# Final layernorm: inverse standard deviation moved from the Pool engine to Scalar and Vector, with the end of the Scalar program reworked

A Trainium2 kernel in raw Bass, reviewed for correctness before it was run.

## The reference

~~~python
import numpy as np
import jax
import jax.numpy as jnp
def _softmax(x, axis=-1):
    return jax.nn.softmax(x, axis=axis)
def _gelu(x):
    return jax.nn.gelu(x, approximate=True)
def _silu(x):
    return jax.nn.silu(x)
def _sigmoid(x):
    return jax.nn.sigmoid(x)
def _layernorm(x, axis=-1, eps=1e-05):
    m = jnp.mean(x, axis=axis, keepdims=True)
    v = jnp.var(x, axis=axis, keepdims=True)
    return (x - m) / jnp.sqrt(v + eps)
def _scatter_add(tgt, idx, src, axis=0):
    return tgt.at[idx].add(src)
def _segment_sum(src, seg, n):
    return jax.ops.segment_sum(src, seg, n)
kernel_name = 'mk_seq_postln_d1_jaxref_r4_1978d0'
def setup_inputs(seed: int=0):
    np.random.seed(seed)
    _w = jnp.asarray
    def _L0_attn_setup():
        import jax, jax.numpy as jnp
        import numpy as np
        import math
        B, S, DM, H = (4, 1024, 256, 16)
        HD = DM // H
        key = jax.random.key(seed)
        ks = jax.random.split(key, 5)
        def xavier(k, shape):
            bound = math.sqrt(6.0 / (shape[0] + shape[1]))
            return jax.random.uniform(k, shape, jnp.float32, -bound, bound)
        return {'x': jax.random.normal(ks[0], (B, S, DM), jnp.float32), 'Wq': xavier(ks[1], (DM, DM)), 'Wk': xavier(ks[2], (DM, DM)), 'Wv': xavier(ks[3], (DM, DM)), 'Wfc': xavier(ks[4], (DM, DM))}
    _L0_attn_in = _L0_attn_setup()
    def _L0_ffn_setup():
        import jax, jax.numpy as jnp
        import numpy as np
        from jax import lax
        B, S, H = (2, 256, 256)
        I = 128
        E = 32
        TOP_K = 4
        N_GROUP = 4
        TOPK_GROUP = 2
        SCALE = 2.5
        N_SHARED = 2
        SH_I = I * N_SHARED
        def _route(tokens, router_weight, router_bias):
            logits = tokens.astype(jnp.float32) @ router_weight.astype(jnp.float32).T
            scores = jax.nn.sigmoid(logits)
            sfc = scores + router_bias[None, :]
            T = tokens.shape[0]
            grp = sfc.reshape(T, N_GROUP, E // N_GROUP)
            group_scores = lax.top_k(grp, 2)[0].sum(-1)
            _, gidx = lax.top_k(group_scores, TOPK_GROUP)
            gmask = jax.nn.one_hot(gidx, N_GROUP, dtype=sfc.dtype).sum(1)
            smask = jnp.broadcast_to(gmask[:, :, None], (T, N_GROUP, E // N_GROUP)).reshape(T, E)
            tmp = jnp.where(smask > 0, sfc, 0.0)
            _, topk_idx = lax.top_k(tmp, TOP_K)
            topk_w = jnp.take_along_axis(scores, topk_idx, axis=1)
            topk_w = topk_w / (topk_w.sum(-1, keepdims=True) + 1e-20)
            topk_w = topk_w * SCALE
            return (topk_idx, topk_w)
        key = jax.random.key(seed)
        ks = jax.random.split(key, 10)
        std = 0.02
        return {'hidden_states': jax.random.normal(ks[0], (B, S, H), jnp.float32), 'router_weight': jax.random.normal(ks[1], (E, H), jnp.float32) * std, 'router_bias': jnp.zeros((E,), jnp.float32), 'gate_w': jax.random.normal(ks[2], (E, I, H), jnp.float32) * std, 'up_w': jax.random.normal(ks[3], (E, I, H), jnp.float32) * std, 'down_w': jax.random.normal(ks[4], (E, H, I), jnp.float32) * std, 'shared_gate_w': jax.random.normal(ks[5], (SH_I, H), jnp.float32) * std, 'shared_up_w': jax.random.normal(ks[6], (SH_I, H), jnp.float32) * std, 'shared_down_w': jax.random.normal(ks[7], (H, SH_I), jnp.float32) * std}
    _L0_ffn_in = _L0_ffn_setup()
    _d = {'L0_attn_x': _L0_attn_in['x'], 'L0_attn_Wq': _L0_attn_in['Wq'], 'L0_attn_Wk': _L0_attn_in['Wk'], 'L0_attn_Wv': _L0_attn_in['Wv'], 'L0_attn_Wfc': _L0_attn_in['Wfc'], 'L0_ffn_router_weight': _L0_ffn_in['router_weight'], 'L0_ffn_router_bias': _L0_ffn_in['router_bias'], 'L0_ffn_gate_w': _L0_ffn_in['gate_w'], 'L0_ffn_up_w': _L0_ffn_in['up_w'], 'L0_ffn_down_w': _L0_ffn_in['down_w'], 'L0_ffn_shared_gate_w': _L0_ffn_in['shared_gate_w'], 'L0_ffn_shared_up_w': _L0_ffn_in['shared_up_w'], 'L0_ffn_shared_down_w': _L0_ffn_in['shared_down_w']}
    _x0 = _d['L0_attn_x']
    _d['L0_attn_x'] = jax.random.normal(jax.random.fold_in(jax.random.key(seed), 1), (4, 1024, 256), dtype=_x0.dtype)
    del _x0
    return _d
def reference(L0_attn_x, L0_attn_Wq, L0_attn_Wk, L0_attn_Wv, L0_attn_Wfc, L0_ffn_router_weight, L0_ffn_router_bias, L0_ffn_gate_w, L0_ffn_up_w, L0_ffn_down_w, L0_ffn_shared_gate_w, L0_ffn_shared_up_w, L0_ffn_shared_down_w):
    def _L0_attn_ref(x, Wq, Wk, Wv, Wfc):
        import jax, jax.numpy as jnp
        import numpy as np
        import math
        B, S, DM, H = (4, 1024, 256, 16)
        HD = DM // H
        b, s, dm = x.shape
        h, hd = (H, dm // H)
        Q = (x @ Wq.T).reshape(b, s, h, hd)
        K = (x @ Wk.T).reshape(b, s, h, hd)
        V = (x @ Wv.T).reshape(b, s, h, hd)
        scores = jnp.einsum('bshd,bstd->bsht', Q, K) / math.sqrt(hd)
        attn = jax.nn.softmax(scores, axis=-1)
        out = jnp.einsum('bsht,bstd->bshd', attn, V).reshape(b, s, dm)
        return out @ Wfc.T
    def _L0_ffn_ref(hidden_states, router_weight, router_bias, gate_w, up_w, down_w, shared_gate_w, shared_up_w, shared_down_w):
        import jax, jax.numpy as jnp
        import numpy as np
        from jax import lax
        B, S, H = (2, 256, 256)
        I = 128
        E = 32
        TOP_K = 4
        N_GROUP = 4
        TOPK_GROUP = 2
        SCALE = 2.5
        N_SHARED = 2
        SH_I = I * N_SHARED
        def _route(tokens, router_weight, router_bias):
            logits = tokens.astype(jnp.float32) @ router_weight.astype(jnp.float32).T
            scores = jax.nn.sigmoid(logits)
            sfc = scores + router_bias[None, :]
            T = tokens.shape[0]
            grp = sfc.reshape(T, N_GROUP, E // N_GROUP)
            group_scores = lax.top_k(grp, 2)[0].sum(-1)
            _, gidx = lax.top_k(group_scores, TOPK_GROUP)
            gmask = jax.nn.one_hot(gidx, N_GROUP, dtype=sfc.dtype).sum(1)
            smask = jnp.broadcast_to(gmask[:, :, None], (T, N_GROUP, E // N_GROUP)).reshape(T, E)
            tmp = jnp.where(smask > 0, sfc, 0.0)
            _, topk_idx = lax.top_k(tmp, TOP_K)
            topk_w = jnp.take_along_axis(scores, topk_idx, axis=1)
            topk_w = topk_w / (topk_w.sum(-1, keepdims=True) + 1e-20)
            topk_w = topk_w * SCALE
            return (topk_idx, topk_w)
        tokens = hidden_states.reshape(-1, H)
        topk_idx, topk_w = _route(tokens, router_weight, router_bias)
        gate_vals = jax.nn.silu(jnp.einsum('th,eih->tei', tokens, gate_w))
        up_vals = jnp.einsum('th,eih->tei', tokens, up_w)
        hidden_vals = gate_vals * up_vals
        expert_out = jnp.einsum('tei,ehi->teh', hidden_vals, down_w)
        sel = jnp.take_along_axis(expert_out, topk_idx[:, :, None], axis=1)
        mixed = (sel * topk_w[:, :, None].astype(sel.dtype)).sum(1)
        mixed = mixed.reshape(hidden_states.shape)
        sg = jax.nn.silu(jnp.einsum('bsh,ih->bsi', hidden_states, shared_gate_w))
        su = jnp.einsum('bsh,ih->bsi', hidden_states, shared_up_w)
        shared = jnp.einsum('bsi,hi->bsh', sg * su, shared_down_w)
        return mixed + shared
    x = L0_attn_x
    x = _layernorm(x + _L0_attn_ref(x, L0_attn_Wq, L0_attn_Wk, L0_attn_Wv, L0_attn_Wfc), axis=-1)
    x = _layernorm(x + _L0_ffn_ref(x, L0_ffn_router_weight, L0_ffn_router_bias, L0_ffn_gate_w, L0_ffn_up_w, L0_ffn_down_w, L0_ffn_shared_gate_w, L0_ffn_shared_up_w, L0_ffn_shared_down_w), axis=-1)
    return x
_drawn_inputs = setup_inputs
def setup_inputs(seed=0):
    import zlib
    import numpy as np
    out = dict(_drawn_inputs(seed))
    spreads = {'L0_ffn_router_bias': (0.0, 0.51)}
    factors = {'L0_ffn_router_weight': 4.564,
     'L0_ffn_gate_w': 3.824,
     'L0_ffn_up_w': 3.778,
     'L0_ffn_down_w': 3.778,
     'L0_ffn_shared_gate_w': 3.405,
     'L0_ffn_shared_up_w': 3.363,
     'L0_ffn_shared_down_w': 3.368}
    for name, (base, spread) in spreads.items():
        noise = np.random.default_rng([zlib.crc32(name.encode()), seed]).standard_normal(out[name].shape)
        drawn = base * np.exp(spread * noise) if base else spread * noise
        out[name] = jnp.asarray(drawn.astype(out[name].dtype))
    for name, factor in factors.items():
        out[name] = (out[name] * factor).astype(out[name].dtype)
    return out
~~~

## The kernel before

This version passed the check below.

Parts that the change does not touch are left out, as marked.

~~~python
from contextlib import ExitStack
import concourse.bass as bass
from concourse import mybir
F32 = mybir.dt.float32
BF16 = mybir.dt.bfloat16
U32 = mybir.dt.uint32
I32 = mybir.dt.int32
ALU = mybir.AluOpType
ACT = mybir.ActivationFunctionType
AX = mybir.AxisListType.X
P = 128
NTOK, DM = 4096, 256
NT = NTOK // P
KC = DM // P
NH = 16
HD = DM // NH
NE, EI = 32, 128
TOPK, NGROUP = 4, 4
GSZ = NE // NGROUP
SHI = 256
SCALE = 2.5
EPS = 1e-5
CT = 512
CH = NTOK // CT
TPC = CT // P
SLOT = 8
GRP = CT // SLOT
QB, KB = 2, 4
HALF = 2
SUP = GRP // 4 // HALF
FIRST_CHUNKS = 4
FIRST_TILES = FIRST_CHUNKS * TPC
CLASSES = FIRST_CHUNKS + 2
VE = CLASSES * NE
GATE_BANKS = ((6, 7), (0, 1))
VALUE_BANKS = OUT_BANKS = (4, 5)
LOGITS_BANK = 3
COUNT_BANKS = (4, 4, 4, 7, 4, 4, 4, 5)
DOWN_BANKS = ((5, 4), (5, 4), (5, 4), (5, 4), (5, 4))
X1T = 4
DOWN_AT_ONCE = 5
SUM_BANKS = {4: 6, 5: 0, 6: 2, 7: 4}
ROW = DM + 8
ID, WT = DM, DM + 1
QUAD = 4
MAXTILES = NTOK * TOPK // P + NE - 1
EBITS = 5
assert NE == 1 << EBITS
SLOTS = 2 * P
PADS = SLOTS + SLOTS // QUAD
REGION = NTOK + P
XROWS = NE * REGION + P + QUAD * P
PAD_PARTS = 4
assert CH == 8
NOWHERE = 1 << 18
# ... lines 56 to 59 left out
SUM_LAG = 3
SUM_GROUPS = FIRST_TILES
SUM_START = SUM_GROUPS + 1
for _t in range(FIRST_TILES):
    assert SUM_START - _t + SUM_LAG <= groups_behind(_t // TPC)
LATE_GROUPS = groups_behind(FIRST_CHUNKS)
COUNTED_FROM = SUM_START + SUM_LAG + 2
# ... lines 67 to 69 left out
def build(nc, xT, x, wqkv, wfc, wr, rbias, wsgu, wsd, wgu, wd, out):
    xs = nc.dram_tensor("expert_rows", [XROWS, ROW], F32).ap()
    z = nc.dram_tensor("pick_rows", [TOPK * NTOK, DM], F32).ap()
    q_slots = nc.dram_tensor("q_slots", [CH, SLOT, DM, GRP], F32).ap()
    k_slots = nc.dram_tensor("k_slots", [CH, SLOT, DM, GRP], F32).ap()
    v_slots = nc.dram_tensor("v_slots", [CH, SLOT, DM, GRP], F32).ap()
    o_slots = nc.dram_tensor("o_slots", [CH, SLOT, DM, GRP], F32).ap()
    with ExitStack() as ctx:
        def sb(name, shape, dt=F32):
            return ctx.enter_context(nc.sbuf_tensor(name, shape, dt))
        def bank(name):
            return ctx.enter_context(nc.psum_tensor(name, [P, 512], F32))
        def sem(name):
            return ctx.enter_context(nc.semaphore(name))
# ... lines 84 to 106 left out
        slot_col = sb("slot_col", [P, 2])
        neg_half = sb("neg_half", [P, TPC])
        pad_rows = sb("pad_rows", [P, ROW])
        outid = sb("outid", [P, TPC, TOPK])
# ... lines 111 to 120 left out
        PT = over(wgu_sb, 14336, HALF, 512)
        O_sb = over(wgu_sb, 15360, HD * GRP)
        xT_sb = [over(wd_sb, i * 1024, KC, CT) for i in range(2)]
        QT = over(wd_sb, 2048, KC, CT)
        KT = over(wd_sb, 3072, KC, CT)
        VT = over(wd_sb, 4096, KC, CT)
        OT = [over(wd_sb, 5120 + i * 1024, KC, CT) for i in range(2)]
        WD_EARLY, GU_EARLY = 5120 // DM, 6144 // (KC * 2 * EI)
        x_sb = [over(prod, i * 1024, TPC, DM) for i in range(2)]
        res = over(prod, 2048, TPC, DM)
        x1T_sb = [over(wd_sb, 7168, KC, CT)] + [over(prod, 3072 + i * 1024, KC, CT) for i in range(X1T - 1)]
        WD_LAST = 7168 // DM
        silu_first = sb("silu_first", [P, 1])
        hsT = [sb(f"hsT{i}", [P, 2, CT]) for i in range(2)]
        hsT_last = wqkv_sb.rearrange("p k c -> p (k c)")[:, 0:2 * CT].rearrange("p (k c) -> p k c", k=2)
        def hs_of(b):
            return hsT[b % 2] if b < DOWN_AT_ONCE + 2 else hsT_last
        smax = sb("smax", [P, HALF, 4 * SUP])
        psum_row = sb("psum_row", [P, HALF, 4 * SUP])
        prec = sb("prec", [P, HALF, 4 * SUP])
        stats = sb("stats", [P, TPC, 6])
        mvt = sb("mvt", [P, TPC, 2])
        vepst = sb("vepst", [P, TPC])
        rstdt = sb("rstdt", [P, TPC])
        nmeant = sb("nmeant", [P, TPC])
        sx = sb("sx", [P, NT * DM])
        def x1_of(b):
            return over(sx, b * TPC * DM, TPC, DM)
        stage = sb("stage", [P, TPC, TOPK, ROW])
        eneg = sb("eneg", [P, TPC * NE])
        eneg1 = sb("eneg1", [P, TPC * NE])
        sig = sb("sig", [P, TPC, NE])
        sfc = sb("sfc", [P, TPC * NE])
        gtop = sb("gtop", [P, TPC * NGROUP, 8])
        gscore = sb("gscore", [P, TPC, NGROUP])
        beats = sb("beats", [P, TPC, NGROUP, NGROUP])
        ties = sb("ties", [P, TPC, NGROUP, NGROUP])
        grank = sb("grank", [P, TPC * NGROUP])
        masked = sb("masked", [P, TPC * NE])
        best = sb("best", [P, TPC, 8])
        bidx = sb("bidx", [P, TPC, 8], U32)
        onehot = sb("onehot", [P, TPC, TOPK, NE], BF16)
        wsel = sb("wsel", [P, TPC, TOPK, NE])
        w4 = sb("w4", [P, TPC, TOPK])
        wsum = sb("wsum", [P, TPC])
        wsum1 = sb("wsum1", [P, TPC])
        wrec = sb("wrec", [P, TPC])
        idw = sb("idw", [P, TPC, TOPK, 2])
        ranks_sb = sb("ranks_sb", [P, TPC + 1, NE])
        rank = sb("rank", [P, TPC, TOPK])
        pos = [sb(f"pos{i}", [P, TPC, TOPK], U32) for i in range(2)]
        late = wsel.rearrange("p t k e -> p (t k e)")
        dstats = [over(late, g * TPC * 6, TPC, 6) for g in range(CH)]
        dmv = [over(late, 192 + g * TPC * 2, TPC, 2) for g in range(CH)]
        dveps = [over(late, 256 + g * TPC, TPC) for g in range(CH)]
        drstd = [over(late, 288 + g * TPC, TPC) for g in range(CH)]
        dnm = [over(late, 320 + g * TPC, TPC) for g in range(CH)]
        cums = sb("cums", [P, CLASSES - 1, NE])
        region_e = sb("region_e", [P, NE])
        behind_u = over(prod, 0, VE).bitcast(U32)
        whole_u = over(prod, VE, VE).bitcast(U32)
        whole = over(prod, 2 * VE, VE + NE)
        ends = over(prod, 3 * VE + NE, NE)
        first_row = over(prod, 3 * VE + 2 * NE, VE + NE)
        lens = over(prod, 4 * VE + 3 * NE, VE)
        tend = over(prod, 5 * VE + 3 * NE, VE)
        past = over(prod, 6 * VE + 3 * NE, 2, VE)
        pend = over(prod, 8 * VE + 3 * NE, 2, VE)
        assert 10 * VE + 3 * NE <= 2048
        jump = over(wfc_sb.rearrange("p k c -> p (k c)"), 0, VE)
        ones_v = over(wfc_sb.rearrange("p k c -> p (k c)"), VE, VE)
        slot_e = sb("slot_e", [P, 2])
        slot_u = sb("slot_u", [P, 2], U32)
        slot_m = sb("slot_m", [P, 2], U32)
        slot_first = sb("slot_first", [P, 2])
        slot_base = sb("slot_base", [P, 2])
        slot_row = sb("slot_row", [P, 4])
        tab = sb("tab", [1, PADS + 8], I32)
        pack = [sb(f"pack{i}", [1, SLOTS // QUAD]) for i in range(2)]
        packed = sb("packed", [1, SLOTS // QUAD], U32)
        before = sb("before", [1, SLOTS // QUAD], U32)
        quadf = sb("quadf", [P, 1], U32)
        ids_last = sb("ids_last", [P, 2], U32)
        ids = [sb(f"ids{i}", [P, 2], U32) for i in range(2)]
        meta = [sb(f"meta{i}", [P, 2, 2]) for i in range(2)]
        kept = [sb(f"kept{i}", [P, 2, 2]) for i in range(2)]
        xtT = [over(prod, i * 2 * DM, 2 * KC * P) for i in range(2)]
        y_sb = [over(prod, (4 + 2 * i) * DM, 2, DM) for i in range(2)]
        xt = [over(prod, 8 * DM + i * 2 * ROW, 2, ROW) for i in range(2)]
        y_last = over(prod, 8 * DM, 2, DM)
        cth = [over(prod, 8 * DM + 4 * ROW + i * 2 * P, 2 * P) for i in range(2)]
        hT = [over(prod, 8 * DM + 4 * ROW + (4 + 2 * i) * P, 2 * P) for i in range(2)]
        ws = [over(prod, 8 * DM + 4 * ROW + 8 * P + i * 2 * KC * 2 * EI, 2, KC * 2 * EI) for i in range(2)]
        early_z = wsgu_sb.rearrange("p k c -> p (k c)")
        early_sum = wqkv_sb.rearrange("p k c -> p (k c)")[:, 2 * CT:2 * CT + 2 * DM]
        zt = {g: over(wgu_sb, (g - 5) * TPC * TOPK * DM, TPC * TOPK, DM).rearrange("p (t k) c -> p t k c", k=TOPK)
              for g in range(FIRST_CHUNKS + 1, CH)}
        zt[FIRST_CHUNKS] = over(stage.rearrange("p t k r -> p (t k r)"), 0, TPC * TOPK, DM)\
            .rearrange("p (t k) c -> p t k c", k=TOPK)
        banks = [bank(f"bank{i}") for i in range(8)]
        tr_ps = banks[4]
        SEMS = """xT_loaded0 xT_loaded1 x_loaded0 x_loaded1 qkv_w small_w big_w consts pads cast zeros bits masks
        q_wr k_wr v_wr o_wr q_rd k_rd v_rd o_rd
        proj_ready evac s_ready smax qk_shift exp_ready p_sum p_rec p_norm pT ptx_ready o_ready o_copied
        y_ready res_ready st mvs veps_ready rstd_ready nmean_ready x1_ready
        x1T_ps x1T_copied logits_ready eneg_ready gu_ready th_ready gth_ready hs_ready sd_ready sx_ready
        route onehot_ready idw_ready staged rank_ready rk pos_ready scat0 scat1 scat2 scat3
        b tabT tab_ready
        xt0 xt1 cX_ps cX_copied cmeta kept ws_ready ids_ready cgu_ps cth_ready ch_ready cy_ps cy_copied
        yscat0 yscat1
        e_free e_z e_half e_sum
        d_a d_ps dst_ready dmv_ready dveps_ready drstd_ready dnm_ready o2_ready stored""".split()
        S = {name: sem(name) for name in SEMS}
        xT_loaded = [S["xT_loaded0"], S["xT_loaded1"]]
        x_loaded = [S["x_loaded0"], S["x_loaded1"]]
        scattered = [S[f"scat{i}"] for i in range(TPC)]
        xt_loaded = [S["xt0"], S["xt1"]]
        y_scattered = [S["yscat0"], S["yscat1"]]
        z_loaded = {g: [sem(f"z_loaded{g}_{t}") for t in range(TPC)] for g in range(FIRST_CHUNKS, CH)}
        NSMALL = 5 * 16
        NCONST = 13
        NBIG = 6
        QUADS = PADS
        block = ctx.enter_context(nc.Block())
        def sum_of(g, t):
            return banks[SUM_BANKS[g] + t // 2][:, (t % 2) * DM:(t % 2 + 1) * DM]
        def wait_apart(eng, semaphore, value):
            goal = value if isinstance(value, int) else eng.snap(eng.to_reg(value))
            eng.wait_ge(S["consts"], NCONST)
            eng.wait_ge(semaphore, goal)
        def n_quads(eng):
            eng.wait_ge(S["tab_ready"], 1)
            return eng.value_load(tab[0:1, QUADS:QUADS + 1], min_val=NTOK * TOPK // P // QUAD - COUNTED_FROM,
                                  max_val=(MAXTILES + QUAD - 1) // QUAD - COUNTED_FROM) + COUNTED_FROM
        def quad_experts(eng, quad):
            return eng.value_load(tab[0:1, bass.ds(quad + SLOTS, 1)], min_val=0, max_val=NE ** (QUAD + 2) - 1)
        def expert(word, slot):
            return (word // NE ** slot) % NE
        def slot_rows(dram, n):
            return dram[n].rearrange("t r g -> r t g")
        @block.sync
        def _(sp):
            def load_xT(n):
                if n >= 2:
                    sp.wait_ge(S["proj_ready"], 6 * (n - 1))
                sp.dma_start(xT_sb[n % 2][:, :, :], xT[n * P:(n + 1) * P, :].rearrange("p (k t) -> p k t", k=KC))\
                    .then_inc(xT_loaded[n % 2], 16)
            def load_x(n):
                if n >= 2:
                    sp.wait_ge(S["res_ready"], 2 * (n - 1))
                sp.dma_start(x_sb[n % 2][:, :, :],
                             x[n * CT:(n + 1) * CT, :].rearrange("(k p) c -> p k c", p=P))\
                    .then_inc(x_loaded[n % 2], 16)
            def write_slots(dram, tensor, n, done, landed):
                sp.wait_ge(S["evac"], 6 * n + done)
                for hh in range(KC):
                    sp.dma_start(slot_rows(dram, n)[hh * P:(hh + 1) * P],
                                 tensor[:, hh, :].rearrange("p (t g) -> p t g", t=SLOT))\
                        .then_inc(landed, 16)
            def write_q(n):
                write_slots(q_slots, QT, n, 2, S["q_wr"])
# ... lines 282 to 448 left out
            sp.wait_ge(S["pads"], 16 * (QUAD + PAD_PARTS))
            def load_rows(pair, par, first):
                rows = [sp.value_load(tab[0:1, bass.ds(pair * QUAD + 2 * par + j, 1)], min_val=0, max_val=XROWS - P)
                        for j in range(2)]
                if not first:
                    sp.wait_ge(S["cX_ps"], 2 * pair + par - 1)
                    sp.wait_ge(S["cmeta"], 2 * pair + par - 1)
# ... lines 456 to 475 left out
        def _(pool):
# ... lines 477 to 480 left out
            pool.memset(ones_b[:, :], 1.0).then_inc(S["consts"], 1)
            pool.memset(neg_half[:, :], -0.5).then_inc(S["consts"], 1)
            pool.memset(pad_rows[:, :], 0.0).then_inc(S["consts"], 1)
            pool.iota(iota_e[:, :], [[1, NE]], base=0, channel_multiplier=0,
# ... lines 485 to 502 left out
            assert NCONST == 13
            def invert(b):
                pool.wait_ge(S["veps_ready"], b + 1)
                pool.tensor_tensor(rstdt[:, :], vepst[:, :], neg_half[:, :], ALU.pow).then_inc(S["rstd_ready"], 1)
            def scatter_rows(e, first, last):
                pool.wait_ge(S["pos_ready"], e + 1)
                for n in range(first, last):
                    i, k = n // TOPK, n % TOPK
                    pool.wait_ge(S["staged"], TPC * e + i + 1)
                    pool.indirect_dma_start(
                        xs, bass.IndirectOffsetOnAxis(ap=pos[e % 2][:, i, k:k + 1], axis=0),
                        stage[:, i, k, :], None, bounds_check=XROWS - 1,
                        oob_is_err=False).then_inc(scattered[i], 16)
            invert(0)
            invert(1)
            scatter_rows(0, 0, 5)
            invert(2)
            scatter_rows(0, 5, 16)
            scatter_rows(1, 0, 7)
            invert(3)
            scatter_rows(1, 7, 16)
            scatter_rows(2, 0, 9)
            invert(4)
            scatter_rows(2, 9, 16)
            scatter_rows(3, 0, 9)
            invert(5)
            scatter_rows(3, 9, 16)
            scatter_rows(4, 0, 10)
            invert(6)
            scatter_rows(4, 10, 16)
            scatter_rows(5, 0, 10)
            invert(7)
            scatter_rows(5, 10, 16)
            scatter_rows(6, 0, 16)
            scatter_rows(7, 0, 16)
            quads = n_quads(pool)
            def scatter_y(pair, par, index, rows):
                wait_apart(pool, S["ids_ready"], pair * 2 + par + 1)
                wait_apart(pool, S["cy_copied"], pair * 2 + par + 1)
                for j in range(2):
                    pool.indirect_dma_start(
                        z, bass.IndirectOffsetOnAxis(ap=index[:, j:j + 1], axis=0),
                        rows[:, j, :], None, bounds_check=TOPK * NTOK - 1,
                        oob_is_err=False).then_inc(y_scattered[par], 16)
            with pool.Fori(0, quads - 1) as quad:
                scatter_y(quad, 0, ids[0], y_sb[0])
                scatter_y(quad, 1, ids[1], y_sb[1])
            scatter_y(quads - 1, 0, ids[0], y_sb[0])
            scatter_y(quads - 1, 1, ids_last, y_last)
            def invert_sums(g, step, first, last):
                pool.wait_ge(S["dveps_ready"], step + 1)
                pool.tensor_tensor(drstd[g][:, first:last], dveps[g][:, first:last], neg_half[:, first:last],
                                   ALU.pow).then_inc(S["drstd_ready"], 1)
            for g in range(CH - 1):
                invert_sums(g, g, 0, TPC)
            invert_sums(CH - 1, CH - 1, 0, 2)
            invert_sums(CH - 1, CH, 2, TPC)
        def quads_with_ends(eng, quads, body, beside=None):
            body(0, 0, False, True)
            body(0, 1, True, True)
            with eng.Fori(1, quads - (SUM_START if beside else 1)) as quad:
                body(quad, 0, True, True)
                body(quad, 1, True, True)
            if beside:
                with eng.Fori(0, SUM_GROUPS) as tile:
                    quad = eng.snap(eng.to_reg(quads - SUM_START + tile))
                    body(quad, 0, True, True)
                    beside(quad, tile, 0)
                    body(quad, 1, True, True)
                    beside(quad, tile, 1)
            body(quads - 1, 0, True, True)
            body(quads - 1, 1, True, False)
        @block.scalar
        def _(act):
            act.wait_ge(S["consts"], NCONST)
            for i in range(QUAD):
                act.dma_start(xs[NE * REGION + (i + 1) * P:NE * REGION + (i + 2) * P, :], pad_rows[:, :])\
                    .then_inc(S["pads"], 16)
            def exponents(p, hf):
                act.wait_ge(S["qk_shift"], 2 * p + hf + 1)
                act.activation(expd[:, hf, :], soft[:, hf, :], ACT.Exp, scale=HD ** -0.5)\
                    .then_inc(S["exp_ready"], 1)
            def stage_rows(e, tiles):
                act.wait_ge(S["x1_ready"], TPC * (e + 1))
                act.wait_ge(S["idw_ready"], 2 * e + 2)
                for i in tiles:
                    if e:
                        act.wait_ge(scattered[i], 16 * TOPK * e)
                    act.activation(stage[:, i, :, 0:DM],
                                   x1_of(e)[:, i, :].unsqueeze(1).broadcast_to([P, TOPK, DM]), ACT.Copy)
                    act.activation(stage[:, i, :, ID:ID + 2], idw[:, i, :, :], ACT.Copy).then_inc(S["staged"], 1)
            def evacuate(a, j):
                act.wait_ge(S["proj_ready"], 6 * a + j + 1)
                if a and j % 2 == 0:
                    act.wait_ge(S[("q_wr", "k_wr", "v_wr")[j // 2]], (64 if j == 4 else 32) * a)
                if j < 4:
                    act.activation((QT, KT)[j // 2][:, j % 2, :], banks[j % 2][:, :], ACT.Copy)\
                        .then_inc(S["evac"], 1)
                else:
                    act.activation(VT[:, j - 4, :].rearrange("p (s q g) -> p s q g", s=SLOT, q=4),
                                   banks[j % 2][:, :].rearrange("p (q s g) -> p s q g", s=SLOT, q=4),
                                   ACT.Copy).then_inc(S["evac"], 1)
            def copy_o(p, hf):
                act.wait_ge(S["o_ready"], 2 * p + hf + 1)
                if p:
                    act.wait_ge(S["o_wr"], 16 * p)
# ... lines 609 to 831 left out
            tanh_of(7, 1)
            act.activation(silu_first[:, :], neg_half[:, 0:1], ACT.Silu)
            quads = n_quads(act)
            def copy_xT(n, par):
# ... lines 836 to 841 left out
                act.wait_ge(S["kept"], n + 1)
                if old is not None:
                    act.wait_ge(y_scattered[par], old)
                to = y_last if final else y_sb[par]
                for j in range(2):
                    last = act.activation(to[:, j, :], banks[6 + par][:, j * DM:(j + 1) * DM], ACT.Copy,
                                          scale=kept[par][:, j, 1:2])
                last.then_inc(S["cy_copied"], 1)
            def keep_meta(n, par):
                act.wait_ge(S["cmeta"], n + 1)
                if not (isinstance(n, int) and n < 2):
                    act.wait_ge(S["ids_ready"], n - 1)
                    act.wait_ge(S["cy_copied"], n - 1)
                act.activation(kept[par][:, :, :], meta[par][:, :, :], ACT.Copy).then_inc(S["kept"], 1)
            def pairs(quad, par, has_prev, has_next):
                n = quad * 2 + par
                keep_meta(n, par)
                if has_next:
                    copy_xT(n + 1, 1 - par)
                act.wait_ge(S["cgu_ps"], n + 1)
                act.activation(cth[par][:, :], banks[par][:, 0:2 * P], ACT.Silu)\
                    .then_inc(S["cth_ready"], 1)
                if has_prev:
                    first = isinstance(n, int) and n < 3
                    copy_y(n - 1, 1 - par, None if first else (quad * 32 if par else quad * 32 - 32))
            def load_early(quad, tile, par):
                if par:
                    return
                act.wait_ge(S["e_free"], tile + 1)
                for i in range(2):
                    act.wait_ge(y_scattered[i], quad * 32 - 32 * SUM_LAG)
                act.dma_start(early_z[:, :], z.rearrange("(n k) c -> n (k c)", k=TOPK)[bass.ds(tile * P, P), :])\
                    .then_inc(S["e_z"], 16)
            copy_xT(0, 0)
            quads_with_ends(act, quads, pairs, load_early)
            act.wait_ge(S["cX_ps"], quads * 2 - 1)
            copy_y(quads * 2 - 1, 1, None, True)
            def finish(g, step, first, last):
                act.wait_ge(S["dnm_ready"], step + 1)
                for t in range(first, last):
                    at = (g * TPC + t) * DM
                    row = sx[:, at:at + DM] if g < FIRST_CHUNKS else sum_of(g, t)
                    done = act.activation(sx[:, at:at + DM], row, ACT.Identity, bias=dnm[g][:, t:t + 1],
                                          scale=drstd[g][:, t:t + 1])
                done.then_inc(S["o2_ready"], 1)
                act.wait_ge(S["o2_ready"], step + 1)
                at = g * CT
                act.dma_start(out[at + first * P:at + last * P, :].rearrange("(t p) c -> p t c", p=P),
                              x1_of(g)[:, first:last, :]).then_inc(S["stored"], 16)
            for g in range(CH - 1):
                finish(g, g, 0, TPC)
            finish(CH - 1, CH - 1, 0, 2)
            finish(CH - 1, CH, 2, TPC)
            act.wait_ge(S["stored"], 16 * (CH + 1))
        @block.tensor
        def _(pe):
            pe.wait_ge(S["qkv_w"], 16)
            def mm(dst, lhsT, rhs, k, n):
                return pe.matmul(dst, lhsT, rhs, start=(k == 0), stop=(k == n - 1))
            q_cols = Q2.rearrange("p (m g) -> p m g", g=GRP)
            k_cols = K2.rearrange("p (m g) -> p m g", g=GRP)
            v_cols = V2.rearrange("p (m g) -> p m g", g=GRP)
            def project(a, j):
                pe.wait_ge(xT_loaded[a % 2], 16 * (a // 2 + 1))
                if 6 * a + j >= 2:
                    pe.wait_ge(S["evac"], 6 * a + j - 1)
                for k in range(KC):
                    last = mm(banks[j % 2][:, :], wqkv_sb[:, k, j * P:(j + 1) * P], xT_sb[a % 2][:, k, :], k, KC)
                last.then_inc(S["proj_ready"], 1)
            def score(p, hf):
                pe.wait_ge(S["q_rd"], 32 * (p + 1))
                pe.wait_ge(S["k_rd"], 128 * (p + 1))
                for i in range(SUP):
                    for c in range(4):
                        g = c * 2 * SUP + hf * SUP + i
                        last = mm(banks[2 + hf][32 * c:32 * (c + 1), i * 64:(i + 1) * 64],
                                  q_cols[:, :, g], k_cols[:, :, g], 0, 1)
                last.then_inc(S["s_ready"], 1)
            def weigh(p, hf):
                pe.wait_ge(S["v_rd"], 64 * (p + 1))
                pe.wait_ge(S["ptx_ready"], 4 * p + 2 * (hf + 1))
                for i in range(SUP):
                    for tb in range(2):
                        for half in range(2):
                            q = 2 * half + tb
                            at = 4 * i + 2 * tb + half
                            last = mm(banks[VALUE_BANKS[hf]][32 * q:32 * (q + 1), i * 64:(i + 1) * 64],
                                      PTx[:, hf, at, :],
                                      v_cols[:, :, q * 2 * SUP + hf * SUP + i], 0, 1)
                last.then_inc(S["o_ready"], 1)
            def out_project(b, pair):
                pe.wait_ge(S["o_rd"], 32 * (b + 1))
                for i in (2 * pair, 2 * pair + 1):
                    for k in range(KC):
                        last = mm(banks[OUT_BANKS[pair]][:, (i % 2) * DM:(i % 2 + 1) * DM],
                                  OT[b % 2][:, k, i * P:(i + 1) * P], wfc_sb[:, k, :], k, KC)
                last.then_inc(S["y_ready"], 1)
            def turn(b, k):
                pe.wait_ge(S["x1_ready"], TPC * (b + 1))
                for i in range(TPC):
                    last = pe.transpose(banks[2 + k][:, i * P:(i + 1) * P], x1_of(b)[:, i, k * P:(k + 1) * P],
                                        ident[:, :])
                last.then_inc(S["x1T_ps"], 1)
# ... lines 945 to 1285 left out
            def sum_rows(g):
                for t in range(TPC):
                    pe.wait_ge(S["d_a"], TPC * (g - FIRST_CHUNKS) + t + 1)
                    at = (g * TPC + t) * DM
                    pe.matmul(sum_of(g, t), ident[:, :], sx[:, at:at + DM], start=(g < DOWN_AT_ONCE), stop=False)
                    for k in range(2):
                        last = pe.matmul(sum_of(g, t), ident[:, :], zt[g][:, t, k, :], start=False,
                                         stop=(k == 1 and (g < DOWN_AT_ONCE or t % 2 == 1)))
                    last.then_inc(S["d_ps"], 1)
            sum_down(5)
            pe.wait_ge(S["cy_copied"], quads * 2)
# ... lines 1297 to 1303 left out
        def _(dve):
# ... lines 1305 to 1352 left out
            def weights(p, hf):
                dve.wait_ge(S["exp_ready"], 2 * p + hf + 1)
                dve.tensor_reduce(psum_row[:, hf, :], parts(expd, hf), AX, ALU.add).then_inc(S["p_sum"], 1)
                dve.wait_ge(S["p_sum"], 2 * p + hf + 1)
                dve.reciprocal(prec[:, hf, :], psum_row[:, hf, :]).then_inc(S["p_rec"], 1)
                dve.wait_ge(S["p_rec"], 2 * p + hf + 1)
                dve.tensor_tensor(parts(soft, hf), parts(expd, hf), spread(prec, hf), ALU.mult)\
# ... lines 1360 to 1395 left out
            def route(b, part):
# ... lines 1397 to 1402 left out
                if part == 0:
                    dve.wait_ge(S["eneg_ready"], b + 1)
                    at(dve.tensor_scalar(eneg1[:, :], eneg[:, :], 1.0, None, ALU.add))
                    after()
                    at(dve.reciprocal(sig[:, :, :].rearrange("p t e -> p (t e)"), eneg1[:, :]))
                    after()
                    at(dve.tensor_tensor(sfc[:, :].rearrange("p (t e) -> p t e", e=NE), sig[:, :, :],
# ... lines 1410 to 1449 left out
                else:
# ... lines 1451 to 1459 left out
                    after()
                    at(dve.reciprocal(wrec[:, :], wsum1[:, :]))
                    after()
                    if b:
# ... lines 1464 to 1690 left out
            def pairs(quad, par, has_prev, has_next, more=True, beside=None):
# ... lines 1692 to 1698 left out
                    .then_inc(S["ch_ready"], 1)
                if has_prev:
                    first = isinstance(n, int) and n < 3
                    label_rows(n - 1, 1 - par, None if first else (quad * 32 if par else quad * 32 - 32))
                if beside:
                    beside()
                if more:
                    found = find_weights(quad + 1, 2 * par)
                    dve.wait_ge(S["cgu_ps"], n + 1)
                    copy_weights(par, found)
            def sum_halves(tile):
                dve.wait_ge(S["e_z"], tile * 16 + 16)
                if not isinstance(tile, int):
                    dve.wait_ge(S["e_sum"], tile)
                dve.tensor_tensor(early_sum[:, :], early_z[:, 0:2 * DM], early_z[:, 2 * DM:], ALU.add)\
                    .then_inc(S["e_free"], 1)
            def sum_row(tile):
                dve.wait_ge(S["e_free"], tile + 2)
                dve.tensor_tensor(early_sum[:, 0:DM], early_sum[:, 0:DM], early_sum[:, DM:], ALU.add)\
                    .then_inc(S["e_half"], 1)
                dve.wait_ge(S["e_half"], tile + 1)
                dve.tensor_tensor(sx[:, bass.ds(tile * DM, DM)], sx[:, bass.ds(tile * DM, DM)], early_sum[:, 0:DM],
                                  ALU.add).then_inc(S["e_sum"], 1)
            dve.memset(slot_first[:, :], 0.0).then_inc(S["e_free"], 1)
            copy_meta(0, 0, 0)
            dve.wait_ge(S["big_w"], 16 * NBIG)
            copy_weights(0, find_weights(0, 0))
            copy_weights(1, find_weights(0, 2))
            pairs(0, 0, False, True)
            pairs(0, 1, True, True)
            with dve.Fori(1, quads - SUM_START) as quad:
                pairs(quad, 0, True, True)
                pairs(quad, 1, True, True)
            first = dve.snap(dve.to_reg(quads - SUM_START))
            pairs(first, 0, True, True)
            pairs(first, 1, True, True, beside=lambda: sum_halves(0))
            with dve.Fori(1, SUM_GROUPS) as tile:
                quad = dve.snap(dve.to_reg(quads - SUM_START + tile))
                pairs(quad, 0, True, True, beside=lambda: sum_row(tile - 1))
                pairs(quad, 1, True, True, beside=lambda: sum_halves(tile))
            pairs(quads - 1, 0, True, True, False, lambda: sum_row(SUM_GROUPS - 1))
            pairs(quads - 1, 1, True, False, False)
            label_rows(quads * 2 - 1, 1, None, True)
            def add_picks(g, tiles):
                for t in tiles:
                    dve.wait_ge(z_loaded[g][t], 16)
                    dve.tensor_tensor(zt[g][:, t, 0:2, :], zt[g][:, t, 0:2, :], zt[g][:, t, 2:4, :], ALU.add)\
                        .then_inc(S["d_a"], 1)
            def scale_mean(g, step, first, last):
                dve.wait_ge(S["drstd_ready"], step + 1)
                dve.scalar_tensor_tensor(out=dnm[g][:, first:last], in0=dmv[g][:, first:last, 0], scalar=-1.0,
                                         in1=drstd[g][:, first:last], op0=ALU.mult, op1=ALU.mult)\
                    .then_inc(S["dnm_ready"], 1)
            def moments(g, first, last):
                for t in range(first, last):
                    if g < FIRST_CHUNKS:
                        at = (g * TPC + t) * DM
                        row = sx[:, at:at + DM]
                    else:
                        dve.wait_ge(S["d_ps"], TPC * (g - FIRST_CHUNKS) + 2 * (t // 2) + 2)
                        row = sum_of(g, t)
                    dve.bn_stats(dstats[g][:, t, :], row).then_inc(S["dst_ready"], 1)
                for t in range(first, last):
                    dve.wait_ge(S["dst_ready"], TPC * g + t + 1)
                    dve.bn_aggr(dmv[g][:, t, :], dstats[g][:, t, :]).then_inc(S["dmv_ready"], 1)
                dve.wait_ge(S["dmv_ready"], TPC * g + last)
                dve.tensor_scalar(dveps[g][:, first:last], dmv[g][:, first:last, 1], EPS, None, ALU.add)\
                    .then_inc(S["dveps_ready"], 1)
            dve.wait_ge(S["e_sum"], FIRST_TILES)
            moments(0, 0, TPC)
            moments(1, 0, TPC)
            add_picks(4, range(TPC))
            moments(2, 0, TPC)
            scale_mean(0, 0, 0, TPC)
            moments(3, 0, TPC)
            scale_mean(1, 1, 0, TPC)
            scale_mean(2, 2, 0, TPC)
            add_picks(5, (0, 1))
            scale_mean(3, 3, 0, TPC)
            moments(4, 0, TPC)
            add_picks(5, (2, 3))
            scale_mean(4, 4, 0, TPC)
            add_picks(6, (0, 1))
            moments(5, 0, TPC)
            add_picks(6, (2, 3))
            add_picks(7, (0, 1))
            scale_mean(5, 5, 0, TPC)
            moments(6, 0, TPC)
            add_picks(7, (2, 3))
            moments(7, 0, 2)
            scale_mean(6, 6, 0, TPC)
            moments(7, 2, TPC)
            scale_mean(7, 7, 0, 2)
            scale_mean(7, 8, 2, TPC)
ROUTE = 39
RK = 3
BSTEPS = 22
def kernel(L0_attn_x, L0_attn_Wq, L0_attn_Wk, L0_attn_Wv, L0_attn_Wfc, L0_ffn_router_weight,
           L0_ffn_router_bias, L0_ffn_gate_w, L0_ffn_up_w, L0_ffn_down_w, L0_ffn_shared_gate_w,
# ... lines 1798 to 1825 left out
    for name, a in ins.items():
        a = np.ascontiguousarray(a)
        arrays[f"in_{name}"] = a
        args.append(nc.dram_tensor(f"in_{name}", a.shape, mybir.dt.from_np(a.dtype), kind="ExternalInput").ap())
    args.append(nc.dram_tensor("out_0", (NTOK, DM), F32, kind="ExternalOutput").ap())
# ... lines 1831 to 1834 left out
~~~

## The change

The closing layernorm got its inverse standard deviation from a Pool `pow` with exponent -0.5. The change computes it as a ScalarE `Sqrt` into a new `dstd` view, followed by a VectorE `reciprocal` at the head of `scale_mean`. The roots are issued up to two groups ahead of the `finish` that uses them, so the statistics of later groups overlap the scaling and storing of earlier ones. The Scalar program now ends once its last output store is issued.

~~~diff
--- before.py
+++ after.py
@@ -172,8 +172,9 @@
         late = wsel.rearrange("p t k e -> p (t k e)")
         dstats = [over(late, g * TPC * 6, TPC, 6) for g in range(CH)]
         dmv = [over(late, 192 + g * TPC * 2, TPC, 2) for g in range(CH)]
         dveps = [over(late, 256 + g * TPC, TPC) for g in range(CH)]
+        dstd = [over(late, 352 + g * TPC, TPC) for g in range(CH)]
         drstd = [over(late, 288 + g * TPC, TPC) for g in range(CH)]
         dnm = [over(late, 320 + g * TPC, TPC) for g in range(CH)]
         cums = sb("cums", [P, CLASSES - 1, NE])
         region_e = sb("region_e", [P, NE])
@@ -228,9 +229,9 @@
         b tabT tab_ready
         xt0 xt1 cX_ps cX_copied cmeta kept ws_ready ids_ready cgu_ps cth_ready ch_ready cy_ps cy_copied
         yscat0 yscat1
         e_free e_z e_half e_sum
-        d_a d_ps dst_ready dmv_ready dveps_ready drstd_ready dnm_ready o2_ready stored""".split()
+        d_a d_ps dst_ready dmv_ready dveps_ready dstd_ready drstd_ready dnm_ready o2_ready stored""".split()
         S = {name: sem(name) for name in SEMS}
         xT_loaded = [S["xT_loaded0"], S["xT_loaded1"]]
         x_loaded = [S["x_loaded0"], S["x_loaded1"]]
         scattered = [S[f"scat{i}"] for i in range(TPC)]
@@ -548,16 +549,8 @@
                 scatter_y(quad, 0, ids[0], y_sb[0])
                 scatter_y(quad, 1, ids[1], y_sb[1])
             scatter_y(quads - 1, 0, ids[0], y_sb[0])
             scatter_y(quads - 1, 1, ids_last, y_last)
-            def invert_sums(g, step, first, last):
-                pool.wait_ge(S["dveps_ready"], step + 1)
-                pool.tensor_tensor(drstd[g][:, first:last], dveps[g][:, first:last], neg_half[:, first:last],
-                                   ALU.pow).then_inc(S["drstd_ready"], 1)
-            for g in range(CH - 1):
-                invert_sums(g, g, 0, TPC)
-            invert_sums(CH - 1, CH - 1, 0, 2)
-            invert_sums(CH - 1, CH, 2, TPC)
         def quads_with_ends(eng, quads, body, beside=None):
             body(0, 0, False, True)
             body(0, 1, True, True)
             with eng.Fori(1, quads - (SUM_START if beside else 1)) as quad:
@@ -887,13 +880,23 @@
                 act.wait_ge(S["o2_ready"], step + 1)
                 at = g * CT
                 act.dma_start(out[at + first * P:at + last * P, :].rearrange("(t p) c -> p t c", p=P),
                               x1_of(g)[:, first:last, :]).then_inc(S["stored"], 16)
-            for g in range(CH - 1):
+            def root(g, step, first, last):
+                act.wait_ge(S["dveps_ready"], step + 1)
+                act.activation(dstd[g][:, first:last], dveps[g][:, first:last], ACT.Sqrt)\
+                    .then_inc(S["dstd_ready"], 1)
+            root(0, 0, 0, TPC)
+            root(1, 1, 0, TPC)
+            for g in range(CH - 3):
                 finish(g, g, 0, TPC)
+                root(g + 2, g + 2, 0, TPC)
+            finish(CH - 3, CH - 3, 0, TPC)
+            root(CH - 1, CH - 1, 0, 2)
+            finish(CH - 2, CH - 2, 0, TPC)
+            root(CH - 1, CH, 2, TPC)
             finish(CH - 1, CH - 1, 0, 2)
             finish(CH - 1, CH, 2, TPC)
-            act.wait_ge(S["stored"], 16 * (CH + 1))
         @block.tensor
         def _(pe):
             pe.wait_ge(S["qkv_w"], 16)
             def mm(dst, lhsT, rhs, k, n):
@@ -1744,8 +1747,10 @@
                     dve.wait_ge(z_loaded[g][t], 16)
                     dve.tensor_tensor(zt[g][:, t, 0:2, :], zt[g][:, t, 0:2, :], zt[g][:, t, 2:4, :], ALU.add)\
                         .then_inc(S["d_a"], 1)
             def scale_mean(g, step, first, last):
+                dve.wait_ge(S["dstd_ready"], step + 1)
+                dve.reciprocal(drstd[g][:, first:last], dstd[g][:, first:last]).then_inc(S["drstd_ready"], 1)
                 dve.wait_ge(S["drstd_ready"], step + 1)
                 dve.scalar_tensor_tensor(out=dnm[g][:, first:last], in0=dmv[g][:, first:last, 0], scalar=-1.0,
                                          in1=drstd[g][:, first:last], op0=ALU.mult, op1=ALU.mult)\
                     .then_inc(S["dnm_ready"], 1)
~~~

## The check

The check is the build for the chip, then a run in the instruction-level simulator with its race detector on. The run must end, and the outputs must be finite and agree with the reference within bounds. The ways it can end:

A. it passes
B. a data race: two accesses to the same memory (SBUF, PSUM or DRAM) that nothing orders, a PSUM bank conflict among them
C. a semaphore race: a wait that different increments can meet, or an increment or clear that is not ordered with a wait and can change what the wait sees
D. deadlock or hang: instructions wait on each other for ever, whether the build finds the cycle, the simulator stops, or the run times out
E. NaN or inf turns up in an output or on the way
F. wrong values: finite, but they differ from the reference by more than the check allows
G. a read of memory that was never written or still holds another tile's data, or an access out of bounds
H. the build refuses the kernel: no space, an operand or instruction that the hardware rules do not allow, or a check of the builder such as low-precision accumulation
I. the chip stops the program with an error

## The review, before the run

**Deadlock (most new ordering).** ACT now runs root 0, root 1, finish 0, root 2, finish 1, …, finish 4, root 6, finish 5, root step 7, finish 6, root step 8, finish steps 7 and 8. The DVE order is unchanged, but each `scale_mean` now waits on ACT. Walking the two together:
- `scale_mean(0)` needs `dstd_ready` 1. Root 0 needs only `dveps_ready` 1, from `moments(0)`.
- `scale_mean(2)` needs root 2. That sits behind finish 0 (`dnm_ready` 1, already given) and needs `dveps_ready` 3 from `moments(2)`.
- `scale_mean(3)` needs root 3, behind finish 1 (`dnm_ready` 2). `moments(3)` is done.
- `scale_mean(4)` needs root 4, behind finish 2. `scale_mean(5)` needs root 5, behind finish 3. `moments(4)` and `moments(5)` come earlier in each case.
- `scale_mean(6)` needs root 6, behind finish 4 (`dnm_ready` 5). `moments(6)` has given `dveps_ready` 7.
- `scale_mean(7, 7, 0, 2)` needs root step 7, behind finish 5 (`dnm_ready` 6). `dveps_ready` 8 comes from `moments(7, 0, 2)`.
- `scale_mean(7, 8, 2, TPC)` needs root step 8, behind finish 6 (`dnm_ready` 7). `dveps_ready` 9 is already given.

No cycle appears. The sums of groups 4 to 7 use bank pairs 6/7, 0/1, 2/3 and 4/5. PE therefore need not wait for a `finish` to free a bank of an earlier sum.

**Counts.** There are nine `dveps_ready`, nine `dstd_ready`, nine `drstd_ready` and nine `dnm_ready` increments, in step order. Each semaphore has one producing engine, and each wait is `step + 1`. The removed Pool code was the other producer of `drstd_ready` in this tail, so nothing is counted twice.

**Space.** `late` holds 4·4·32 = 512 words. `dnm` ends at 320 + 32 = 352, and `dstd` takes 352 to 384. It overlaps no other view and stays inside `wsel`. Old `wsel` accesses appear to belong to DVE routing. ACT writes `dstd` only after `dveps_ready`, which comes from much later DVE work. Pool's old write of `drstd` rested on the same ordering.

**Data ordering.**
- `dveps` goes from DVE to ACT through `dveps_ready`.
- `dstd` goes from ACT to DVE through `dstd_ready`.
- `drstd` is read by the next DVE instruction only after `dve.wait_ge(S["drstd_ready"], step + 1)`. That closes the same-engine read-after-write.
- ACT reads `drstd` and `dnm` after `dnm_ready`, which follows that wait.
- In group 7, columns 0:2 and 2:4 are disjoint, so ACT may read one half while DVE writes the other.

**Build and numerics.** One more semaphore brings the total to about 111 of the 256 on the core, of which some are reserved. `Sqrt` is an ordinary activation, and its input is variance plus 1e-5, so it is positive. The Trainium skill's page on ScalarE activation LUTs puts measured sqrt error at 58 ULP on [1,2) and lists identity among the functions in every table set. Accuracy is ample, and the alternating `Sqrt` and `Identity` calls need not thrash tables. VectorE `reciprocal` is already used in `weights` and `route`.

**Least trusted place.** The deleted `act.wait_ge(S["stored"], 16 * (CH + 1))` was the only visible wait on the output stores. Those DMAs may still be in flight when ACT's program ends. On a chip this leans on whatever the kernel's end waits for. In the check, nothing visible later overwrites `sx` or reads `out`, and the nine stores cover disjoint rows. The source of each store is finished first, by `act.wait_ge(S["o2_ready"], step + 1)`. The simulator should drain queued DMAs before outputs are compared. The remaining risk is a check that objects to an unawaited completion, or a run cut off before the last rows land.

Chances: A 72%, B 6%, C 7%, D 4%, E 3%, F 3%, G 2%, H 2%, I 1%.

Forecast: A

## The result

The version failed with a semaphore race.

~~~text
SemaphoreRace: The program ends on core 0 but no engine of the core is ordered after these semaphore increments. Wait for each on core 0 before the program ends (a plain Pool drain also waits for Pool's own DMAs):
  semaphore $194 stored: Activation (I-2064) (incremented it to 16), Activation (I-2073) (incremented it to 32), Activation (I-2082) (incremented it to 48), 5 more, and last Activation (I-2130) (incremented it to 144)
~~~

## The repair

A later version passed the same check. Against the failing version:

~~~diff
--- before.py
+++ after.py
@@ -890,18 +890,19 @@
             for g in range(CH - 3):
                 finish(g, g, 0, TPC)
                 root(g + 2, g + 2, 0, TPC)
             finish(CH - 3, CH - 3, 0, TPC)
             root(CH - 1, CH - 1, 0, 2)
             finish(CH - 2, CH - 2, 0, TPC)
             root(CH - 1, CH, 2, TPC)
             finish(CH - 1, CH - 1, 0, 2)
             finish(CH - 1, CH, 2, TPC)
+            act.wait_ge(S["stored"], 16 * (CH + 1))
         @block.tensor
         def _(pe):
             pe.wait_ge(S["qkv_w"], 16)
             def mm(dst, lhsT, rhs, k, n):
                 return pe.matmul(dst, lhsT, rhs, start=(k == 0), stop=(k == n - 1))
             q_cols = Q2.rearrange("p (m g) -> p m g", g=GRP)
             k_cols = K2.rearrange("p (m g) -> p m g", g=GRP)
             v_cols = V2.rearrange("p (m g) -> p m g", g=GRP)
             def project(a, j):
~~~

## Why

The cause is one deleted line at the end of the Scalar program: `act.wait_ge(S["stored"], 16 * (CH + 1))`.

`stored` is incremented in one printed place. In `finish`, the output DMA carries `.then_inc(S["stored"], 16)`. The calls are `finish(0)` to `finish(6)`, then two for group 7, which makes nine DMAs and 9 · 16 = 144. With `CH` equal to 8, the deleted goal `16 * (CH + 1)` is also 144. So the old wait could be met only when all nine stores had completed.

After the deletion nothing printed waits on `stored`. The wait inside `finish`, `act.wait_ge(S["o2_ready"], step + 1)`, stands before the DMA and orders its source data. It says nothing of the DMA's completion. The last `finish` issues its store and Scalar's program ends. No engine is then ordered after any of the nine increments, and that is the message: "no engine of the core is ordered after these semaphore increments."

The numbers agree. The tool lists three increments, "5 more" and a last one, nine in all, ending at 144.

The instruction names agree too, if each wait counts as one instruction. A four-tile `finish` is a wait, four activations, a wait and a DMA, or seven. A `root` is a wait and an activation, or two.
- From finish 0 to finish 1, with `root(2)` between, is nine: I-2064 to I-2073, then I-2082.
- Six such gaps reach finish 6, for 54.
- The next gap is `root` at step 8 plus a five-instruction half `finish`, for seven.
- The last gap is another half `finish`, for five.
- 2064 + 54 + 7 + 5 = 2130, the last instruction named.

So the reported increments are the nine output stores.

The one semaphore that the change adds, `dstd_ready`, is not in the report. Every `dstd_ready` increment is waited on by `dve.wait_ge(S["dstd_ready"], step + 1)`, and the `dnm_ready` increments by `finish`.

The repair is a single added line, the same wait put back after the last `finish`. It cures the fault and does not merely silence the check. Because 144 is the full total, no partial mix of DMA completions can reach it, even though nine DMAs share the semaphore. Scalar cannot end until every store has signalled completion.

The repair leaves the rest of the change alone, and that version passed. So these have no part in the failure: the `Sqrt` roots, `dstd`, the reciprocal in `scale_mean`, the removal of the Pool `pow`, and the interleaving of `root` and `finish`.

The evidence does not settle whether the failing version's output values were right at the moment the program ended. The tool reported the ordering and no values.

## On a chip

It could do harm: the Trainium skill's page on DMA says that data is known to have landed only when the full completion increment has arrived, so a program that ends without that wait has no proof that the last rows of `out` are in DRAM. Late increments could also reach `stored` after the program has ended. Whether the runtime waits for outstanding DMAs at the end of a kernel is not shown, so actual harm is not settled.

## The review in hindsight

The review found the line and named the failure, but gave C only 7% and forecast A. It wrote that the deleted wait "was the only visible wait on the output stores", and then that "The simulator should drain queued DMAs before outputs are compared."

That second sentence went wrong. Nothing printed supports it, and it answers a question about values. The check also includes a race detector, which asks whether some engine is ordered after each DMA's increment, whatever the outputs hold.

The evidence was in the code. `then_inc(S["stored"], 16)` runs nine times, and after the change no printed wait names `stored`. The version that passed ended with a wait for exactly 16 · 9 = 144, so the line was the only shown order between the stores and the end of the program. "The remaining risk is a check that objects to an unawaited completion" was the right suspicion. No line of code closed it, so it should have carried the forecast.

The walk over deadlock, the counts of the four statistics semaphores, and the placing of `dstd` at 352 to 384 were sound, and the repaired version bears them out.

## What to carry to other kernels

When a change touches the end of an engine's program, list every semaphore that a DMA increments and find the wait that covers its final total. A DMA's increment that no engine is ordered after fails this check, whatever the output values are. A wait before a store can order its source data but says nothing of its completion. For a store issued from Scalar, as here, look for a wait on the store's own semaphore; the tool's message says that a plain Pool drain also waits for Pool's own DMAs. One wait for the full sum, here 9 · 16 = 144, covers several stores that share a semaphore.
